# A change to a kernel

A Trainium2 kernel in raw Bass. Each change is traced through the code before it is run; then its result is given, and at the end why.

## The inputs

From the reference program:

~~~python
kernel_name = 'mk_prb_d2_jaxref_r8_79cd21'
~~~

The reference program's inputs, by name, type and shape:

~~~text
L0_attn_hidden_states: float32 [4, 1024, 128]
L0_attn_Wq: float32 [128, 1024]
L0_attn_bq: float32 [1024]
L0_attn_Wk: float32 [128, 1024]
L0_attn_bk: float32 [1024]
L0_attn_Wv: float32 [128, 1024]
L0_attn_bv: float32 [1024]
L0_attn_Wb: float32 [128, 16]
L0_attn_bb: float32 [16]
L0_attn_Wfd: float32 [128, 16]
L0_attn_bfd: float32 [16]
L0_attn_fast_decay_bias: float32 [16]
L0_attn_Wsd: float32 [128, 16]
L0_attn_bsd: float32 [16]
L0_attn_slow_decay_bias: float32 [16]
L0_attn_Wfg: float32 [128, 16]
L0_attn_bfg: float32 [16]
L0_attn_Wsg: float32 [128, 16]
L0_attn_bsg: float32 [16]
L0_attn_Wg: float32 [128, 1024]
L0_attn_bg: float32 [1024]
L0_attn_onorm_w: float32 [64]
L0_attn_Wo: float32 [1024, 128]
L0_attn_bo: float32 [128]
L0_attn_resonance_flux: float32 []
L0_ffn_w_gate: float32 [352, 128]
L0_ffn_w_up: float32 [352, 128]
L0_ffn_w_down: float32 [128, 352]
L1_attn_y: float32 [2, 256, 128]
L1_attn_Wq: float32 [128, 128]
L1_attn_Wk: float32 [128, 128]
L1_attn_Wv: float32 [128, 128]
L1_attn_Wp: float32 [128, 128]
L1_attn_bp: float32 [128]
L1_ffn_Wg: float32 [128, 8]
L1_ffn_bg: float32 [8]
L1_ffn_W1: float32 [8, 128, 512]
L1_ffn_b1: float32 [8, 512]
L1_ffn_W2: float32 [8, 512, 128]
L1_ffn_b2: float32 [8, 128]
~~~

## The kernel

This version passes the check below. Parts that the changes do not touch are left out, as marked.

~~~python
from contextlib import ExitStack
import concourse.bass as bass
import numpy as np
from concourse import mybir
F32 = mybir.dt.float32
BF16 = mybir.dt.bfloat16
ALU = mybir.AluOpType
ACT = mybir.ActivationFunctionType
AX = mybir.AxisListType.X
ds = bass.ds
P = 128
D = 128
B, L = 4, 1024
T = B * L // P
H0, DK = 16, 64
HD = H0 * DK
INNER = 352
BLOCK = 16
# ... lines 19 to 33 left out
TIES_DOWN = 1.0 - 2.0 ** -22
class Count:
    def __init__(self, eng, sem, per=0):
        self.eng, self.sem, self.per, self.base, self.n = eng, sem, per, 0, 0
# ... lines 38 to 42 left out
    def link(self, ins):
        self.done(ins)
        self.eng.wait_ge(self.sem, self.base + self.n)
    def end(self):
        assert self.n == self.per, (self.n, self.per)
def layer_kernel(nc, a, out):
    ctx = ExitStack()
    with ctx:
# ... lines 51 to 71 left out
        qk_s = nc.dram_tensor("qk_s", (2, 3, P, B * L), BF16, kind="Internal").ap()
        banks = ctx.enter_context(nc.psum_tensor("banks", [P, 8 * 512], F32))
        bank = [banks[:, 512 * n:512 * n + 512] for n in range(8)]
# ... lines 75 to 92 left out
        fc = sb("fc", [P, T * D], scope=s1)
        xn = sb("xn", [P, T, D], scope=s1)
        xq = sb("xq", [P, T, D], scope=s1)
        fa = sb("fa", [P, T * D], scope=s1)
        above_fa = sb("above_fa", [P, T * D], scope=s1)
        fsc = sb("fsc", [P, 2, T * D // BLOCK], scope=s1)
        NW = 6 * P + INNER
        wraw = sb("wraw", [P, NW], scope=s1)
        wqt = sb("wqt", [P, NW], scope=s1)
# ... lines 102 to 104 left out
        silu_g = sb("silu_g", [P, 2, INNER], scope=s1)
        hid = sb("hid", [P, 2, INNER], scope=s1)
        hq = sb("hq", [P, 2, INNER], scope=s1)
        hqT = sb("hqT", [P, 2, 3, P], scope=s1)
        fc_top = fc[:, T * D - NW:T * D]
# ... lines 110 to 193 left out
        S = sb("S", [P, DK, DK], scope=s3)
# ... lines 195 to 254 left out
        earlier = sb("earlier", [P, P], scope=sP)
# ... lines 256 to 292 left out
        wq_done = sem("wq_done")
        wt_done = sem("wt_done")
        wT_done = sem("wT_done")
        xq_done = sem("xq_done")
# ... lines 297 to 302 left out
        hsign_done = sem("hsign_done")
        v_ffn = sem("v_ffn")
        hq_done = sem("hq_done")
        h_turned = sem("h_turned")
        hT_done = sem("hT_done")
        down_done = sem("down_done")
        ffn_added = sem("ffn_added")
# ... lines 310 to 312 left out
        p_sq_q = ffn_added
# ... lines 314 to 320 left out
        p_stored = [sem(f"p_stored{n}") for n in range(2)] + [hq_done, h_turned]
        res_out, res_in = hT_done, down_done
        prj_sems = p_stored[2:4] + [res_out, res_in, ffn_added]
# ... lines 324 to 428 left out
        ln_sems = [hsign_done, wq_done, wt_done, wT_done, xq_done, ld, ld1, sign_done, v_ffn]
# ... lines 430 to 439 left out
        def end_phase(eng):
            phases[eng] = phases.get(eng, 0) + 5
            eng.drain().then_inc(phase, 1)
            eng.wait_ge(phase, phases[eng])
        def tile(buf, i):
            return buf[:, i, :] if isinstance(i, int) else buf[:, ds(i, 1), :].rearrange("p a d -> p (a d)")
        def layernorm(dve, c, src, dst, turned, layer):
            tot, mean, rstd = stats[:, 0, :], stats[:, 1, :], stats[:, 2, :]
            c.link(dve.tensor_reduce(tot, src[:, :, :], AX, ALU.add))
            c.link(dve.tensor_scalar(mean, tot, 1.0 / D, None, ALU.mult))
            c.link(dve.tensor_tensor(dst[:, :, :], src[:, :, :], mean.unsqueeze(2).to_broadcast([P, T, D]), ALU.subtract))
            sq = turned[:, :].rearrange("p (t d) -> p t d", d=D)
            c.link(dve.tensor_tensor(sq, dst[:, :, :], dst[:, :, :], ALU.mult))
            c.link(dve.tensor_reduce(tot, sq, AX, ALU.add))
            dve.tensor_scalar(mean, tot, 1.0 / D, LN_EPS, ALU.mult, ALU.add).then_inc(var_done, 1)
            dve.wait_ge(std_done, layer + 1)
            c.link(dve.reciprocal(rstd, tot))
            c.link(dve.tensor_tensor(dst[:, :, :], dst[:, :, :], rstd.unsqueeze(2).to_broadcast([P, T, D]), ALU.mult))
        FP = T // 2
        gate2, up2 = (banks[:, 512 * n:512 * n + 1024].rearrange("p (y w) -> p y w", y=2)[:, :, 0:INNER] for n in (1, 3))
        down2 = banks[:, 512 * 6:512 * 8].rearrange("p (y w) -> p y w", y=2)[:, :, 0:D]
        turn2 = banks[:, 512 * 6:512 * 8].rearrange("p (y w) -> p y w", y=2)[:, :, P:4 * P]
        STEPS1 = B * H1 // 2
        A_UNITS = [(t, c) for t in range(TB) for c in ((1, 0) if t >= 4 else (0,))]
        B_UNITS = [(j, c) for j in range(TB) for c in ((0, 1) if j < 4 else (1,))]
        UNITS, LAG = len(A_UNITS), 3
        def schedule(s):
            for k in range(UNITS):
                if k == 2:
                    yield "m", s - 1, 0
                if k == 3:
                    yield "t", s - 3, 0
                yield "a", s, k
                if k < LAG:
                    yield "b", s - 2, UNITS - LAG + k
                else:
                    yield "b", s - 1, k - LAG
                if k >= UNITS - TB:
                    yield "v", s - 2, k - (UNITS - TB)
        program = [x for s in range(STEPS1 + 3) for x in schedule(s) if 0 <= x[1] < STEPS1]
        ring = [x for x in program if x[0] in "amb"]
        place = {x: n for n, x in enumerate(ring)}
        def slot(x):
            return place[x] % 3
        def slot_of(x):
            return banks[:, 1024 * slot(x):1024 * slot(x) + 1024].rearrange("p (e w) -> p e w", e=2)
        def wait_slot(eng, x):
            if place[x] >= 3:
                kind, s, k = ring[place[x] - 3]
                if kind == "a":
                    eng.wait_ge(a_read, UNITS * s + k + 1)
                elif kind == "m":
                    eng.wait_ge(m_read, s + 1)
                else:
                    eng.wait_ge(b_read, UNITS * s + k + 1)
        def a_width(k):
            t, c = A_UNITS[k]
            return min(512, (t + 1) * P - 512 * c)
        def b_span(k):
            j, c = B_UNITS[k]
# ... lines 500 to 521 stand in the diff
        tb = inv_mem[:, PT * SUB * SUB:2 * PT * SUB * SUB].rearrange("p (t n) -> p t n", t=PT)
        tt = inv_mem[:, 2 * PT * SUB * SUB:3 * PT * SUB * SUB].rearrange("p (t n) -> p t n", t=PT)
        iprod = inv_mem[:, 3 * PT * SUB * SUB:3 * PT * SUB * SUB + PT * (SUB - 1) * (SUB - 1)]
        PART_AT = 2
        INVERSE = ((1, 2, 3), (4, 5, 6), (7, 8), (9,), (10,), (11,), (12,), (13,), (14,), (15,))
        GROUPS = 4 * T
        MASKS, ZERO_AT = 9, 22
        TILE_IN = 16 * (6 + 3 * NB)
        def first(k):
            return k // 4 % TB == 0
        def later(k):
            return sum(not first(j) for j in range(k + 1))
        def heads(k):
            g = k % 4
            return [(m, 4 * g + m, slice(64 * (m % 2), 64 * (m % 2) + 64), m // 2) for m in range(4)]
        def inverse_of(k, lv):
            if lv == 0:
                return xc0[:, k // 4 % 2, 4 * (k % 4):4 * (k % 4) + 4, :]
            return (xc1, xc2, tw)[lv - 1][:, k % 2, :, :]
        def slot4(k):
            return bank[4 * (k % 2):4 * (k % 2) + 4]
        HALVES = (slice(0, 64), slice(64, 128))
        def quarters(lv):
            return [(0, HALVES[0], HALVES[1])] if lv == LEVELS - 1 else [(b, HALVES[b], HALVES[b]) for b in range(2)]
        def products(k, lv, b):
            at = (0, 0, 256)[lv]
            return slot4(k)[3 - b if lv == 0 else b][:, at:at + 4 * (SUB << lv)]
        def updates(k, lv, b):
            at = (64, 128, 0)[lv]
            return slot4(k)[3 - b if lv == 0 else b][:, at:at + 4 * (SUB << lv)]
        def span4(k, first_bank, banks_):
            at = 512 * (4 * (k % 2) + first_bank)
            return banks[:, at:at + 512 * banks_]
        def chunk_sync(sp):
            pj = proj_s.rearrange("(t p) n -> t p n", p=P)
            def load_part(c):
                for n in range(2):
                    sp.wait_ge(nblk_out[n], 16 * (PT // 2) * (c + 1))
                for j in range(NB):
                    q, part_ = j // 2, slice(SUB * (j % 2), SUB * (j % 2) + SUB)
                    for t in range(PT):
                        sp.dma_start(nb[j:P:NB, t, :].rearrange("h (s o) -> h s o", o=SUB), nblk_s[PT * c + t, q, part_, :, part_].rearrange("s h o -> h s o")).then_inc(nb_in, 16)
            def store_part(c):
                sp.wait_ge(inv_set, 2 * c + 2)
                for kind, src in ((0, tb), (1, tt)):
                    sp.dma_start(blk_s[PT * c:PT * c + PT, kind, :, :, :, :].rearrange("t h j s o -> (h j) t (s o)"), src).then_inc(inv_out, 16)
# ... lines 568 to 591 left out
            for e in range(2):
                for k, src in enumerate((gates_s[H0 + e:2 * H0:2, :], gates_s[2 * H0 + e:3 * H0:2, :], vnorm_s[e:H0:2, :])):
                    for b in range(B):
                        sp.dma_start(bd[64 * e:64 * e + 64, k, b, :], src[:, b * L:b * L + L].rearrange("h (c o) -> h c o", c=TB)).then_inc(bd_in, 16)
# ... lines 596 to 624 left out
            for e in range(2):
                for k, src in enumerate((gam[:, 0], gam[:, 1], cend[:, 0], cend[:, 1])):
                    sp.dma_start(cf_s[e, k].rearrange("g j t o -> (g j) (t o)"), src[64 * e:64 * e + 64].rearrange("p t o -> p (t o)")).then_inc(gate_out, 16)
# ... lines 628 to 668 left out
        def chunk_pool(pool):
# ... lines 670 to 703 left out
            def bound_step(t):
# ... lines 705 to 707 left out
                bs.link(pool.tensor_tensor(bt[:, :, :, :], old, bd[:, 0:2, :, t].unsqueeze(2).to_broadcast([P, 2, 3, B]), ALU.mult))
                bs.link(pool.tensor_tensor(bt[:, :, 2, :], bt[:, :, 2, :], bd[:, 2, :, t].unsqueeze(1).to_broadcast([P, 2, B]), ALU.add))
# ... lines 710 to 733 left out
            def scale_values(k):
# ... lines 735 to 738 left out
                pool.tensor_tensor(nycv[:, k % 2, :, P:2 * P].rearrange("p h (m v) -> p h m v", m=2),
                                  cf[:, i % 2, 32:64].rearrange("p (m h) -> p h m", m=2)[:, 4 * g:4 * g + 4, :].unsqueeze(3).to_broadcast([P, 4, 2, DK]),
                                  qkv_t[:, i % 2, 2 * HD + 256 * g:2 * HD + 256 * g + 256].rearrange("p (h v) -> p h v", v=DK).unsqueeze(2).to_broadcast([P, 4, 2, DK]),
# ... lines 742 to 1035 left out
        def chunk_dve(dve, seq):
# ... lines 1037 to 1040 left out
            for t in range(SUB):
                w = 2 + t
                src, dst = cc[:, t % 2], cc[:, (t + 1) % 2]
                fd_, sd_ = (gu[:, k, :, t].unsqueeze(2).to_broadcast([P, T, w]) for k in range(2))
                fg_, sg_ = (gu[:, k, :, t].unsqueeze(2).to_broadcast([P, T, w + 1]) for k in (2, 3))
                seq.link(dve.tensor_tensor(ca[:, 0, :, 0:w], src[:, 0, :, 0:w], fd_, ALU.mult))
                seq.link(dve.tensor_tensor(ca[:, 1, :, 0:w], src[:, 1, :, 0:w], sd_, ALU.mult))
                seq.link(dve.scalar_tensor_tensor(out=dst[:, 0, :, 0:w], in0=ca[:, 1, :, 0:w], scalar=rf_c[:, 0:1], in1=ca[:, 0, :, 0:w], op0=ALU.mult, op1=ALU.add))
                seq.link(dve.scalar_tensor_tensor(out=dst[:, 1, :, 0:w], in0=ca[:, 0, :, 0:w], scalar=rf_c[:, 0:1], in1=ca[:, 1, :, 0:w], op0=ALU.mult, op1=ALU.add))
                seq.link(dve.tensor_copy(dst[:, :, :, w], one_rf[:, 0:1].unsqueeze(2).to_broadcast([P, 2, T])))
                seq.link(dve.tensor_tensor(ca[:, 0, :, 0:w + 1], dst[:, 0, :, 0:w + 1], fg_, ALU.mult))
                seq.link(dve.tensor_tensor(ca[:, 1, :, 0:w + 1], dst[:, 1, :, 0:w + 1], sg_, ALU.mult))
# ... lines 1053 to 1059 left out
            def inverse_row(c, s_):
# ... lines 1061 to 1063 left out
                seq.link(dve.tensor_tensor(pr, lower_[:, :, s_, 0:s_].unsqueeze(2).to_broadcast(sh), rows[:, :, 0:s_, 0:s_].rearrange("p t j k -> p t k j"), ALU.mult))
# ... lines 1065 to 1086 left out
            for j in range(NB):
                for m in range(2):
# ... lines 1089 to 1094 left out
                    seq.link(dve.tensor_tensor(ca[:, 0, :, 0:SUB], prev[0], pv[:, j, :, 2 * m].unsqueeze(2).to_broadcast(wide), ALU.mult))
                    seq.link(dve.tensor_tensor(ca[:, 1, :, 0:SUB], prev[1], pv[:, j, :, 2 * m + 1].unsqueeze(2).to_broadcast(wide), ALU.mult))
# ... lines 1097 to 1111 left out
            seq.link(dve.tensor_tensor(own, pq[:, 0:NB - 1, :, :].rearrange("p j t q -> p j (t q)"), bmask[:, 1:NB].unsqueeze(2).to_broadcast([P, NB - 1, 4 * T]), ALU.mult))
            seq.link(dve.tensor_reduce(flat, own.rearrange("p j n -> p n j"), AX, ALU.add))
            seq.link(dve.tensor_scalar(yp[:, :, 0:4:3], yp[:, :, 0:4:3], bmask[:, 0:1], None, ALU.add))
            for m in range(2):
                seq.link(dve.tensor_tensor(ca[:, 0, :, 0:SUB], glc[:, :, 0, :], yp[:, :, m].unsqueeze(2).to_broadcast(wide), ALU.mult))
                seq.link(dve.tensor_tensor(ca[:, 1, :, 0:SUB], glc[:, :, 1, :], yp[:, :, 2 + m].unsqueeze(2).to_broadcast(wide), ALU.mult))
# ... lines 1118 to 1123 left out
            def keep_scores(k):
# ... lines 1125 to 1128 left out
                dve.tensor_tensor(stk[:, k % 2, :, 0:P].rearrange("p (k e) t -> p e k t", e=2),
                                  span4(k, 0, 2).rearrange("p (e k w t) -> p e k w t", e=2, w=2, t=P)[:, :, :, 1, :],
                                  umask[:, :].unsqueeze(1).unsqueeze(1).to_broadcast([P, 2, 2, P]), ALU.mult).then_inc(st_set, 1)
# ... lines 1132 to 1140 left out
            def keep_update(k, lv):
# ... lines 1142 to 1150 left out
                for out_, rows, right in quarters(lv):
# ... lines 1152 to 1154 left out
                    else:
                        last = dve.scalar_tensor_tensor(out=inverse_of(k, lv + 1)[right, :, 0:w], in0=inverse_of(k, lv)[right, :, :], scalar=halves[right, lv, 0:1],
                                                        in1=new_, op0=ALU.mult, op1=ALU.subtract)
# ... lines 1158 to 1176 left out
            def new_state(k, step):
# ... lines 1178 to 1181 left out
                if step == 0:
                    dve.wait_ge(z_mm, k + 1)
                if k == 0 and step == 0:
                    dve.wait_ge(pc_in, 32)
                if i % TB == TB - 1:
                    if step == 2:
# ... lines 1188 to 1193 left out
                if step == 0:
                    ch.link(dve.tensor_tensor(zs[:, :, :], st, zz, ALU.add))
                if step < 2:
                    ch.link(dve.tensor_tensor(za[:, step], zv[:, :, step:step + 1, :].to_broadcast(sh), pcv[:, :, :, step:step + 1].to_broadcast(sh), ALU.mult))
# ... lines 1198 to 1202 left out
            def put_output(k, step):
# ... lines 1204 to 1207 left out
                if step == 0:
# ... lines 1209 to 1211 left out
                for e in (0, 1) if step == 0 else ():
                    oq = bk[2 + e][:, 256:512].rearrange("p (h m v) -> p h m v", m=2, v=DK)
                    gm_ = cf[:, n, 0:32].rearrange("p (m h) -> p h m", m=2)[:, 4 * g + e:4 * g + 4:2, :].unsqueeze(3).to_broadcast([P, 2, 2, DK])
                    ch.link(dve.tensor_tensor(oa[:, e:4:2, :, :], oq, gm_, ALU.mult))
                if step == 0:
# ... lines 1217 to 1220 left out
            def check_bound():
# ... lines 1222 to 1226 left out
                for j in range(2):
                    seq.link(dve.tensor_tensor(bh[:, j], cols3[:, :, j, :], bnx[:, :, j].unsqueeze(1).to_broadcast(wide4), ALU.mult))
# ... lines 1229 to 1274 left out
        def capped(eng):
            eng.wait_ge(flag_set, 1)
            flag = eng.value_load(capped_flag[0:1, 0:1], min_val=0, max_val=1)
            return eng.If(flag > 0)
        @block.sync
        def _(sp):
# ... lines 1281 to 1284 left out
            for m, w in enumerate(("w_gate", "w_up")):
                for c in range(3):
                    rows = min(P, INNER - P * c)
                    sp.dma_start(wraw[0:rows, (3 * m + c) * P:(3 * m + c + 1) * P],
                                 a[w][P * c:P * c + rows, :]).then_inc(ld1, 16)
            sp.dma_start(wraw[:, 6 * P:NW], a["w_down"]).then_inc(ld1, 16)
# ... lines 1291 to 1325 left out
            with capped(sp):
                sp.dma_start(rf_col[:, :], a["rf"].partition_broadcast(P)).then_inc(ld3, 16)
                for j in range(2):
                    for b in range(B):
                        p0 = j * B * H0 + b * H0
                        for buf, kind in ((gdec, 1 + j), (gout, 3 + j)):
                            sp.dma_start(buf[p0:p0 + H0, :], gates_s[kind * H0:kind * H0 + H0, b * L:b * L + L]).then_inc(ld3, 16)
# ... lines 1333 to 1351 left out
            for dst, src in ((wq1, a["W1q"]), (wk1, a["W1k"])):
                sp.dma_start(dst[:, :].rearrange("p (h d) -> p h d", d=D1), src.rearrange("p r (e c) -> p (r e) c", e=2)[:, :, 0:D1]).then_inc(ld5, 16)
# ... lines 1354 to 1369 left out
            sp.dma_start(xs_s.rearrange("(t p) d -> p t d", p=P), zero_t[:, :].unsqueeze(1).to_broadcast([P, NT, D])).then_inc(zero_out, 16)
# ... lines 1371 to 1376 left out
            def load_pairs(r, some=range(12)):
# ... lines 1378 to 1380 left out
                for e in range(2):
                    for m in range(6):
                        if 6 * e + m not in some:
                            continue
                        rows = slice(64 * e + D1 * m, 64 * e + D1 * m + D1)
                        for z, level, dst in ((0, of_q[m], q_parts[rows, n, :, :]), (1, of_k[m], k_parts[rows, n, :, :])):
                            src = qk_s[z, level, :, b * L:b * L + L].rearrange("(h d) t -> d h t", d=D1)
                            h = 4 * (r % 4) + e
                            sp.dma_start(dst, src[:, h:h + 3:2, :]).then_inc(qk_in[n], 16)
            sp.wait_ge(xs_out, 16 * T)
            for j in range(NT + 6):
                if j < NT and j % 2 == 0:
                    if j >= 8:
                        sp.wait_ge(xt_mm, j - 6)
                    w = min(2, NT - j)
                    sp.dma_start(xst[:, j // 2 % 4, 0:w, :], xs_t[j:j + w].rearrange("a p d -> p a d")).then_inc(xs_in[j // 2 % 4], 16)
                if j >= 6:
                    sp.wait_ge(y_set, j - 5)
                    sp.dma_start(ys_t[j - 6], ysb[:, (j - 6) % 4, :]).then_inc(y_out[(j - 6) % 4], 16)
                if j == 8:
                    for n in range(4):
                        sp.wait_ge(parts_out[n], 96)
                    sp.wait_ge(qk_init, 10)
                if 8 <= j < 20:
                    load_pairs(0, [j - 8])
            load_pairs(1)
            for r in range(2, STEPS1 // 2):
                load_pairs(r)
            ov = out.rearrange("(t p) d -> p t d", p=P)
            for i in range(T // 4):
                sp.wait_ge(pr_added, i + 1)
                sp.dma_start(ov[:, 4 * i:4 * i + 4, :], res[:, 4 * i:4 * i + 4, :]).then_inc(out_stored, 16)
            sp.wait_ge(out_stored, 16 * (T // 4))
        @block.gpsimd
        def _(pool):
            pool.memset(wraw[:, :], 0.0).then_inc(const_set, 1)
            pool.memset(ident[:, :], 0.0).then_inc(const_set, 1)
            pool.memset(ones_row[:, :], 1.0).then_inc(const_set, 1)
            pool.wait_ge(const_set, 3)
            pool.affine_select(out=ident[:, :], in_=ident[:, :], compare_op=ALU.not_equal, fill=1.0, base=0,
                               pattern=[[-1, P]], channel_multiplier=1).then_inc(const_set, 1)
            pool.memset(ones3[:, :], 1.0).then_inc(bias_set, 1)
            pool.wait_ge(xq_done, 1)
            pool.memset(bias3[:, :], 0.0).then_inc(bias_set, 1)
            pool.wait_ge(ld2, 144)
            split = Count(pool, bias_split)
            split.link(pool.tensor_copy(bias_h[:, 0, :], bias_p[:, :]))
            split.link(pool.tensor_tensor(bias_r[:, 0, :], bias_p[:, :], bias_h[:, 0, :], ALU.subtract))
# ... lines 1429 to 1434 stand in the diff
            for i in range(T + 1):
                if i >= 1:
                    pool.wait_ge(v_prj, i + 1)
                    pool.tensor_tensor(prj_f[:, i - 1, H0:2 * H0], prj_f[:, i - 1, H0:2 * H0], sb_tok[:, i - 1, :], ALU.mult).then_inc(p_sq, 1)
                if i < T:
                    pool.wait_ge(p_silu, 8 * i + 6)
                    if i:
                        pool.wait_ge(p_red, 3 * i)
                    x = prj[:, i % 4, 2 * HD:3 * HD]
                    pool.tensor_tensor(prj_sq[:, 2, :], x, x, ALU.mult).then_inc(p_sq, 1)
            pool.wait_ge(p_silu, 8 * T)
            pool.memset(gl[:, 0:3 * T // 4, :, :], 0.0).then_inc(cc_set, 1)
            pool.wait_ge(p_red, 3 * T)
            pool.memset(gl[:, 3 * T // 4:T, :, :], 0.0).then_inc(cc_set, 1)
            end_phase(pool)
            chunk_pool(pool)
            with capped(pool):
                pool.memset(mix[:, :], 0.0).then_inc(swap_set, 1)
                for n, off in enumerate((64, -64)):
                    pool.wait_ge(swap_set, n + 1)
                    pool.affine_select(out=mix[:, :], in_=mix[:, :], compare_op=ALU.not_equal, fill=1.0, base=off,
                                       pattern=[[-1, P]], channel_multiplier=1).then_inc(swap_set, 1)
                mv = mem_s.rearrange("(b t) (h d) -> b h t d", b=B, h=H0)
                with pool.Fori(0, L // (2 * STEPS)) as i:
                    for n in range(2):
                        pool.wait_ge(stepped[n], i + 1)
                        for b in range(B):
                            pool.dma_start(mv[b, :, ds(i * (2 * STEPS) + n * STEPS, STEPS), :], obuf[b * H0:b * H0 + H0, n, :, :])\
                                .then_inc(o_stored[n], 16)
                for n in range(2):
                    pool.wait_ge(o_stored[n], L // (2 * STEPS) * 64)
            end_phase(pool)
            for x in again:
                pool.sem_clear(x).then_inc(cleared, 1)
            pool.wait_ge(cleared, len(prj_sems) + len(again))
            pool.drain()
            for i in range(T):
                pool.wait_ge(om_in[i % 3], 32 * (i // 3 + 1))
                if i >= 2:
                    pool.wait_ge(og_set, i - 1)
                pool.tensor_tensor(gated[:, i % 2, :], om[:, i % 3, 0, :], om[:, i % 3, 1, :], ALU.mult).then_inc(o_gated, 1)
                if 4 <= i < 8:
                    pool.memset(q_parts[:, i % 2, i // 2 % 2, :], 0.0).then_inc(qk_init, 1)
                elif 8 <= i < 12:
                    pool.memset(k_parts[:, i % 2, i // 2 % 2, :], 0.0).then_inc(qk_init, 1)
                elif 12 <= i < 14:
# ... lines 1481 to 1502 left out
            for s in range(STEPS1):
                for j in range(TB):
                    pool.wait_ge(b_read, UNITS * s + B_UNITS.index((j, j // 4)) + 1)
                    diagonal = probs[:, s % 2, :, prob_at(j):prob_at(j) + P]
                    pool.affine_select(out=diagonal, in_=diagonal, compare_op=ALU.is_ge, fill=0.0, base=0,
                                       pattern=[[0, 2], [1, P]], channel_multiplier=-1).then_inc(diag_cut, 1)
                for t in range(4 * s, min(4 * s + 4, T)):
                    pool.indirect_dma_start(xnT1[:, P * t:P * t + P], None, ys_s[:, :], bass.IndirectOffsetOnAxis(ap=pos_i[:, t:t + 1], axis=0)).then_inc(g_in, 16)
        @block.tensor
        def _(pe):
            pe.wait_ge(const_set, 4)
            pe.wait_ge(wq_done, 1)
            for n in range(6):
                pe.transpose(bank[n // 3][:, P * (n % 3):P * (n % 3 + 1)], wqt[:, P * n:P * (n + 1)], ident[:, :])
            for c in range(3):
                w = min(P, INNER - P * c)
                last = pe.transpose(bank[2][0:w, P * c:P * (c + 1)], wqt[:, 6 * P + P * c:6 * P + P * c + w], ident[:, :])
            last.then_inc(wt_done, 1)
            pe.wait_ge(wT_done, 3)
            def turn_x(p):
                if p == 0:
                    pe.wait_ge(xq_done, 1)
                pe.wait_ge(xT_done, 2 * p)
                for y in range(2):
                    pe.transpose(bank[0][:, P * y:P * y + P], xn[:, 2 * p + y, :], ident[:, :])
                for y in range(2):
                    last = pe.transpose(bank[0][:, 2 * P + P * y:3 * P + P * y], xq[:, 2 * p + y, :], ident[:, :])
                last.then_inc(x_turned, 1)
            def gate_up(p):
                pe.wait_ge(xT_done, 2 * p + 2)
                if p:
                    pe.wait_ge(hid_done, p)
                for n in range(2):
                    for y in range(2):
                        last = pe.matmul(bank[1 + y + 2 * n][:, 0:INNER], xqT[:, y, :], wguT[:, n, 0:INNER], start=True, stop=True)
                    last.then_inc(gu_done, 1)
            def gate_logits(p):
                if p == 0:
                    pe.wait_ge(ld2, 144)
                else:
                    pe.wait_ge(g_raw, 2 * p)
                pe.matmul(bank[5][0:5 * H0, 0:2 * P], wgate[:, :], xnT[:, 2 * P * p:2 * P * p + 2 * P], start=True, stop=True)
                for y in range(2):
                    at = 2 * P + H0 * y
                    last = pe.matmul(bank[5][:, at:at + H0], xnT[:, 2 * P * p + P * y:2 * P * p + P * y + P], wgate[:, 0:H0], start=True, stop=True)
                last.then_inc(g_mm, 1)
            def turn_hidden(p):
                pe.wait_ge(hq_done, p + 1)
                pe.wait_ge(hT_done, 2 * p)
                for y in range(2):
                    for c in range(3):
                        w = min(P, INNER - P * c)
                        last = pe.transpose(bank[6 + y][0:w, P + P * c:2 * P + P * c], hq[:, y, P * c:P * c + w], ident[:, :])
                last.then_inc(h_turned, 1)
            def down(p):
                pe.wait_ge(hT_done, 2 * p + 2)
                pe.wait_ge(ffn_added, p)
                for y in range(2):
                    for c in range(3):
                        w = min(P, INNER - P * c)
                        last = pe.matmul(bank[6 + y][:, 0:D], hqT[0:w, y, c, :], wdT[0:w, c, :], start=(c == 0), stop=(c == 2))
                last.then_inc(down_done, 1)
            turn_x(0)
            gate_up(0)
            turn_x(1)
            gate_logits(0)
            for p in range(FP + 1):
                if p >= 1:
                    turn_hidden(p - 1)
                if p + 1 < FP:
                    gate_up(p + 1)
                if p >= 1:
                    down(p - 1)
                if p + 2 < FP:
                    turn_x(p + 2)
                if p + 1 < FP:
                    gate_logits(p + 1)
            end_phase(pe)
            pe.wait_ge(bias_in, 16)
            for i in range(T):
                for n in range(8):
                    if i:
                        pe.wait_ge(p_silu, 8 * (i - 1) + n + 1)
                    pe.matmul(bank[n], xnT[:, P * i:P * i + P], wproj[:, 512 * n:512 * n + 512], start=True, stop=False)
                    pe.matmul(bank[n], ones3[:, :], bias3[:, 512 * n:512 * n + 512], start=False, stop=True).then_inc(p_mm, 1)
            pe.wait_ge(p_var, 2)
            for t in range(T):
                if t % 4 == 0:
                    pe.wait_ge(p_silu, 8 * (T - 1) + t // 4 + 1)
                if t == T - 4:
                    pe.wait_ge(p_var, 4)
                last = pe.transpose(bank[t // 4][0:H0, P * (t % 4):P * (t % 4) + P], vv[:, t, :], ident[:, :])
                if t % 4 == 3:
                    last.then_inc(vv_turned, 1)
            end_phase(pe)
            chunk_pe(pe)
            with capped(pe):
                pe.wait_ge(r_ready, 1)
                with pe.Fori(0, L // (2 * STEPS)) as i:
                    for s in range(2 * STEPS):
                        pe.wait_ge(updated, 2 * STEPS * i + s + 1)
                        for n in range(8):
                            last = pe.matmul(bank[n], mix[:, :], Snew[:, 512 * n:512 * n + 512], start=True, stop=True)
                        last.then_inc(mixed, 1)
                        if s % STEPS == STEPS - 1:
                            n = s // STEPS
# ... lines 1609 to 1779 left out
        def _(act):
# ... lines 1781 to 1787 left out
            act.copy(wdT[0:INNER - 2 * P, 2, :], bank[2][0:INNER - 2 * P, 2 * P:3 * P]).then_inc(wT_done, 1)
# ... lines 1789 to 1797 left out
            def keep_hidden(p):
                act.wait_ge(h_turned, p + 1)
                act.wait_ge(down_done, p)
                act.copy(hqT[:, :, 0:2, :], turn2[:, :, 0:2 * P].rearrange("p y (c w) -> p y c w", c=2)).then_inc(hT_done, 1)
                act.copy(hqT[0:INNER - 2 * P, :, 2, :], turn2[0:INNER - 2 * P, :, 2 * P:3 * P]).then_inc(hT_done, 1)
# ... lines 1803 to 1810 left out
            for p in range(FP + 1):
                if p >= 1:
                    keep_hidden(p - 1)
                if p + 1 < FP:
                    gate(p + 1)
                if p + 2 < FP:
                    keep_x(p + 2)
                if p + 1 < FP:
                    keep_logits(p + 1)
                if p == FP - 2:
                    act.wait_ge(g_raw, 2 * FP)
# ... lines 1822 to 1853 left out
            with capped(act):
                with act.Fori(0, L // (2 * STEPS)) as i:
                    for s in range(2 * STEPS):
# ... lines 1857 to 1862 left out
                        act.activation(S[:, :, :].rearrange("p k v -> p (k v)"), banks[:, :], ACT.Copy, scale=cap[:, 5:6]).then_inc(state_set, 1)
            end_phase(act)
            for i in range(T + 7):
# ... lines 1866 to 1870 left out
                if 1 <= i <= T:
                    j = i - 1
                    act.wait_ge(o_var, j + 1)
                    act.activation(orn[:, j % 2, :], orn[:, j % 2, :], ACT.Sqrt, bias=on_eps[:, 0:1], scale=1.0 / DK).then_inc(o_std, 1)
# ... lines 1875 to 1917 left out
                        act.wait_ge(parts_out[y % 4], 48)
                    act.copy(parts[:, y % 4, 0, :], banks[:, 1024 * (y % 4):1024 * (y % 4) + 1024]).then_inc(hi_set, 1)
                if y:
                    act.wait_ge(rest_set, y)
                    act.copy(parts[:, (y - 1) % 4, 1, :], rest[:, (y - 1) % 2, :]).then_inc(mid_set, 1)
            def turn_slots(j):
                act.wait_ge(xt_mm, j + 1)
                if j >= 2:
                    act.wait_ge(h_mm, j - 1)
                act.copy(xsT[:, j % 2, :], bank[j % 2][:, 0:P]).then_inc(xt_set, 1)
            for n in range(4):
                act.wait_ge(parts_out[n], 96)
            turn_slots(0)
            for k in range(NT):
                if k + 1 < NT:
                    turn_slots(k + 1)
                if k >= 2:
                    act.wait_ge(e_mm, k - 1)
                act.wait_ge(h_mm, k + 1)
                for c in range(4):
                    act.activation(hT1[:, k % 2, c, :], bank[2 + k % 2][:, P * c:P * c + P], ACT.Silu, bias=wt[:, k % 3, 2 * HID + c:2 * HID + c + 1]).then_inc(h_silu, 1)
            for n in range(4):
                act.wait_ge(y_out[n], 16 * len(range(n, NT, 4)))
            for kind, s, k in program:
                if kind == "b":
                    if k == 0 and s >= 2:
                        act.wait_ge(av2_mm, s - 1)
                    first, end = b_span(k)
                    j = B_UNITS[k][0]
                    at, w = prob_at(j) + first - P * j, end - first
                    act.wait_ge(b_mm, UNITS * s + k + 1)
                    act.activation(probs[:, s % 2, :, at:at + w], slot_of((kind, s, k))[:, :, 0:w], ACT.Exp, scale=D1 ** -0.5).then_inc(b_read, 1)
                elif kind == "m" and s >= 2:
                    keep_values(s - 2)
            for s in range(STEPS1 - 2, STEPS1):
                keep_values(s)
            for g in range(T // 4):
                act.wait_ge(o1_turned, g + 1)
                if g >= 2:
                    act.wait_ge(pr_mm, g - 1)
                act.copy(oT1[:, g % 2, :], bank[g % 2]).then_inc(o1T_set, 1)
        @block.vector
        def _(dve):
            seq = Count(dve, v_seq)
            dve.wait_ge(ld, 64)
# ... lines 1963 to 1972 stand in the diff
                dve.wait_ge(silu_done, p + 1)
                dve.wait_ge(gu_done, 2 * p + 2)
                dve.tensor_tensor(hid[:, :, :], silu_g[:, :, :], up2, ALU.mult).then_inc(hid_done, 1)
            def add_down(p):
                dve.wait_ge(down_done, p + 1)
                dve.tensor_tensor(res[:, 2 * p:2 * p + 2, :], res[:, 2 * p:2 * p + 2, :], down2, ALU.add).then_inc(ffn_added, 1)
# ... lines 1979 to 1991 stand in the diff
                    dve.wait_ge(g_raw, 2 * FP)
                    dve.tensor_tensor(sb_tok[:, :, :], sb_tok[:, :, :], beta_row[:, 0:2 * H0:2].unsqueeze(1).to_broadcast([P, T, H0]), ALU.add).then_inc(b_summed, 1)
                    dve.wait_ge(ld2, 144)
                    dve.tensor_tensor(bgate[:, 2:3], bgate[:, 0:1], bgate[:, 1:2], ALU.add).then_inc(g_bias, 1)
            add_down(FP - 1)
            end_phase(dve)
            for lv in range(LEVELS):
                q = P // (2 * SUB << lv)
                seq.link(dve.tensor_reduce(half4[:, :, 0:q], ident[:, :].rearrange("p (q a t) -> p a q t", q=q, a=2), AX, ALU.add))
                seq.link(dve.tensor_reduce(halves[:, lv, :], half4[:, :, 0:q], AX, ALU.add))
            seq.link(dve.tensor_reduce(bmask[:, :], ident[:, :].rearrange("p (h j) -> p j h", j=NB), AX, ALU.add))
            dve.wait_ge(ld2, 144)
            dve.scalar_tensor_tensor(out=rf_abs[:, :], in0=rf_c[:, :], scalar=-1.0, in1=rf_c[:, :], op0=ALU.mult, op1=ALU.max).then_inc(rf_set, 1)
            seq.link(dve.tensor_scalar(one_rf[:, :], rf_c[:, :], 1.0, None, ALU.add))
            dve.memset(prj_eps[:, :], 1e-6).then_inc(bias_set, 1)
            dve.wait_ge(bias_set, 3)
            dve.wait_ge(sb_root, 1)
            prc = Count(dve, v_prj)
            dve.wait_ge(cleared, len(prj_sems))
            prc.link(dve.tensor_copy(prj_f[:, :, 2 * H0:3 * H0], sb_tok[:, :, :]))
            pv_ = Count(dve, p_var)
            for i in range(T + 1):
                if i == T - 2:
                    dve.wait_ge(p_red, 3 * (T - 4))
                    for _ in range(2):
                        pv_.link(dve.tensor_tensor(vv[:, 0:T - 4, :], vv[:, 0:T - 4, :], sb_tok[:, 0:T - 4, :], ALU.mult))
                if i >= 1:
                    dve.wait_ge(p_std, i)
                    prc.link(dve.reciprocal(prj_f[:, i - 1, 0:2 * H0], prj_n[:, (i - 1) % 2, 1, :]))
                if i < T:
                    dve.wait_ge(p_sq_q, 2 * i + 1)
                    dve.tensor_reduce(prj_n[:, i % 2, 0, 0:H0], prj_sq[:, 0, :].rearrange("p (h d) -> p h d", d=DK), AX, ALU.add).then_inc(p_red, 1)
                if i >= 1:
                    t = i - 1
                    dve.wait_ge(p_sq, 2 * i)
                    qkv3 = prj[:, t % 4, 0:3 * HD].rearrange("p (h d) -> p h d", d=DK)
                    dve.tensor_tensor(qkv3, qkv3, prj_f[:, t, :].unsqueeze(2).to_broadcast([P, 3 * H0, DK]), ALU.mult).then_inc(p_normed, 1)
                if i < T:
                    for w, dst in ((1, prj_n[:, i % 2, 0, H0:2 * H0]), (2, vv[:, i, :])):
                        if w == 1:
                            dve.wait_ge(p_sq_q, 2 * i + 2)
                        else:
                            dve.wait_ge(p_sq, 2 * i + 1)
                        dve.tensor_reduce(dst, prj_sq[:, w, :].rearrange("p (h d) -> p h d", d=DK), AX, ALU.add).then_inc(p_red, 1)
            dve.wait_ge(p_red, 3 * T)
# ... lines 2037 to 2040 left out
            with capped(dve):
# ... lines 2042 to 2051 left out
                with dve.Fori(0, L // (2 * STEPS)) as i:
# ... lines 2053 to 2055 left out
                    for s in range(2 * STEPS):
# ... lines 2057 to 2064 left out
                        rec.link(dve.tensor_tensor(prod[:, :, :], S[:, :, :], k_.unsqueeze(2).to_broadcast([P, DK, DK]), ALU.mult))
                        rec.link(dve.tensor_reduce(small[:, 0, :], prod[:, :, :].rearrange("p k v -> p v k"), AX, ALU.add))
                        rec.link(dve.scalar_tensor_tensor(out=small[:, 1, :], in0=small[:, 0, :], scalar=gcur[:, 1, s:s + 1], in1=v_, op0=ALU.mult, op1=ALU.add))
                        rec.link(dve.tensor_tensor(outer[:, :, :], k_.unsqueeze(2).to_broadcast([P, DK, DK]),
                                                   small[:, 1, :].unsqueeze(1).to_broadcast([P, DK, DK]), ALU.mult))
# ... lines 2070 to 2079 left out
                        rec.link(dve.tensor_tensor(prod[:, :, :], S[:, :, :], q_.unsqueeze(2).to_broadcast([P, DK, DK]), ALU.mult))
# ... lines 2081 to 2092 left out
            oc.link(dve.tensor_tensor(res[:, :, :], res[:, :, :], bout.unsqueeze(1).to_broadcast([P, T, D]), ALU.add))
            for i in range(T + 3):
# ... lines 2095 to 2100 left out
                if 1 <= i <= T:
# ... lines 2102 to 2107 left out
                    dve.tensor_tensor(og[:, y, :].rearrange("p (h d) -> p h d", d=DK), gated[:, y, :].rearrange("p (h d) -> p h d", d=DK),
                                      orn[:, y, :].unsqueeze(2).to_broadcast([P, H0, DK]), ALU.mult).then_inc(og_set, 1)
# ... lines 2110 to 2120 left out
            for g in range(T // 4):
                four = xn1[:, 4 * g:4 * g + 4, :]
                dve.tensor_tensor(four, four, stats[:, 2, 4 * g:4 * g + 4].unsqueeze(2).to_broadcast([P, 4, D]), ALU.mult).then_inc(norm_done, 1)
            dve.wait_ge(mask_set, 10)
            dve.wait_ge(ld6, 48)
            for g in range(T // 4):
# ... lines 2127 to 2130 left out
                dve.tensor_tensor(logit[:, 4 * g:4 * g + 4, :], v_ps[:, :, D:D + E1], bg1[:, :].unsqueeze(1).to_broadcast([P, 4, E1]), ALU.add).then_inc(v_set, 1)
# ... lines 2132 to 2136 left out
            dve.tensor_tensor(rt[:, 0, :, :], logit[:, :, :], top.unsqueeze(2).to_broadcast(wide), ALU.subtract).then_inc(r_ready1, 1)
# ... lines 2138 to 2141 left out
            seq.link(dve.tensor_tensor(share, share, rs[:, 0, :].unsqueeze(2).to_broadcast(wide), ALU.mult))
            seq.link(dve.tensor_reduce(top_w[:, :], share, AX, ALU.max))
            best, cand = rt[:, 0, :, :], rt[:, 2, :, :]
            numbers = number[:, 0:E1].unsqueeze(1).to_broadcast(wide)
            seq.link(dve.tensor_tensor(best, share, top_w[:, :].unsqueeze(2).to_broadcast(wide), ALU.is_ge))
            seq.link(dve.scalar_tensor_tensor(out=cand, in0=numbers, scalar=-float(E1), in1=best, op0=ALU.add, op1=ALU.mult))
            seq.link(dve.tensor_reduce(rs[:, 1, :], cand, AX, ALU.min))
            dve.scalar_tensor_tensor(out=best, in0=numbers, scalar=-float(E1), in1=rs[:, 1, :].unsqueeze(2).to_broadcast(wide),
# ... lines 2150 to 2155 left out
            for step in (1, 2, 4, 8, 16):
                seq.link(dve.tensor_tensor(scan[:, 1 - y, PAD:PAD + T, :], scan[:, y, PAD:PAD + T, :], scan[:, y, PAD - step:PAD - step + T, :], ALU.add))
# ... lines 2158 to 2161 left out
            seq.link(dve.tensor_tensor(by_e, count.unsqueeze(2).to_broadcast([P, E1, T]), times_p[:, :].unsqueeze(1).to_broadcast([P, E1, T]), ALU.is_gt))
# ... lines 2163 to 2165 left out
            for step in (1, 2, 4):
                seq.link(dve.tensor_tensor(escan[:, 1 - y, EP:EP + E1], escan[:, y, EP:EP + E1], escan[:, y, EP - step:EP - step + E1], ALU.add))
# ... lines 2168 to 2171 left out
            seq.link(dve.tensor_tensor(rank[:, :, :], rank[:, :, :], start_e[:, :].unsqueeze(1).to_broadcast(wide), ALU.add))
# ... lines 2173 to 2175 left out
            seq.link(dve.tensor_tensor(full[:, :, :], end_e.unsqueeze(1).to_broadcast([P, NT, E1]), number[:, :].unsqueeze(2).to_broadcast([P, NT, E1]), ALU.is_le))
# ... lines 2177 to 2179 left out
            for y in range(2 * B):
# ... lines 2181 to 2183 left out
                dve.tensor_tensor(rest[:, y % 2, :], banks[:, 1024 * (y % 4):1024 * (y % 4) + 1024], parts[:, y % 4, 0, :], ALU.subtract).then_inc(rest_set, 1)
                dve.wait_ge(mid_set, y + 1)
                dve.tensor_tensor(parts[:, y % 4, 2, :], rest[:, y % 2, :], parts[:, y % 4, 1, :], ALU.subtract).then_inc(lo_set, 1)
# ... lines 2187 to 2199 left out
            seq.link(dve.tensor_tensor(res[:, :, :], res[:, :, :], bp1[:, :].unsqueeze(1).to_broadcast([P, T, D]), ALU.add))
# ... lines 2201 to 2214 left out
            def split_maxima(s):
# ... lines 2216 to 2223 left out
                onc.link(dve.tensor_tensor(mx_rest[:, :, :], top, at[0], ALU.subtract))
                onc.link(dve.tensor_copy(at[1], mx_rest[:, :, :]))
                dve.tensor_tensor(at[2], mx_rest[:, :, :], at[1], ALU.subtract).then_inc(max_split, 1)
            for kind, s, k in program:
# ... lines 2228 to 2233 left out
                elif kind == "m":
# ... lines 2235 to 2237 left out
                    dve.tensor_tensor(q_less[:, s % 2, :], q_parts[:, (s // 2) % 2, s % 2, :], slot_of((kind, s, k)).rearrange("p e w -> p (e w)"), ALU.subtract).then_inc(m_read, 1)
                elif kind == "t":
# ... lines 2240 to 2243 left out
                    dve.tensor_tensor(o_all[:, b * TB:b * TB + TB, 2 * D1 * p:2 * D1 * p + 2 * D1].rearrange("p t (e d) -> p t e d", d=D1), o_ps[:, :, :, 0:D1],
                                      inv_o[:, :, :].unsqueeze(3).to_broadcast([P, TB, 2, D1]), ALU.mult).then_inc(o_norm, 1)
# ... lines 2246 to 2304 left out
~~~

## The check

Each version is built for the chip and then run in the instruction-level simulator with its race detector on. The run must end, and the outputs must be finite and agree with the reference within bounds. A version can fail by a data race, a semaphore race, a deadlock, NaN or inf, wrong values, a read of memory that it has not written, or a refusal by the build. The simulator fills memory that was never written with NaN and refuses most reads of bytes that still belong to an earlier tile.

## Change 1, to the kernel above

~~~diff
--- before.py
+++ after.py
@@ -500,22 +500,28 @@
             return max(P * j, 512 * c), 512 * c + 512
         def prob_at(j):
             return sum(TB - x for x in range(j)) * P
-        def quantize(dve, c, src, n, y, step, sc, dst, before_last):
+        def round_blocks(dve, c, src, n, y, step, sc):
             def blocks(x):
                 return x.rearrange("p (n k) -> p n k", k=BLOCK)
-            def spread(x):
-                return x.unsqueeze(2).to_broadcast([P, n, BLOCK])
             scale, inv = sc[:, 0, 0:n], sc[:, 1, 0:n]
             c.link(dve.tensor_reduce(scale, blocks(src), AX, ALU.max, apply_absolute_value=True))
             c.link(dve.tensor_scalar(scale, scale, 1.0 / 6.0, 1e-12, ALU.mult, ALU.max))
             c.link(dve.reciprocal(inv, scale))
-            c.link(dve.scalar_tensor_tensor(out=blocks(y), in0=blocks(src), scalar=TIES_DOWN, in1=spread(inv), op0=ALU.mult, op1=ALU.mult))
+            c.link(dve.scalar_tensor_tensor(out=blocks(y), in0=blocks(src), scalar=TIES_DOWN, in1=inv.unsqueeze(2).to_broadcast([P, n, BLOCK]), op0=ALU.mult, op1=ALU.mult))
             c.link(dve.tensor_scalar(step.bitcast(I32), y.bitcast(I32), EXPONENT, None, ALU.bitwise_and))
             c.link(dve.tensor_scalar(step, step, 1.0, ROUNDER, ALU.max, ALU.mult))
             c.link(dve.tensor_tensor(y, y, step, ALU.add))
-            c.link(dve.tensor_tensor(y, y, step, ALU.subtract))
-            before_last()
-            return dve.tensor_tensor(blocks(dst), blocks(y), spread(scale), ALU.mult)
+            return dve.tensor_tensor(y, y, step, ALU.subtract)
+        def scaled(eng, y, n, sc, dst):
+            def blocks(x):
+                return x.rearrange("p (n k) -> p n k", k=BLOCK)
+            return eng.tensor_tensor(blocks(dst), blocks(y), sc[:, 0, 0:n].unsqueeze(2).to_broadcast([P, n, BLOCK]), ALU.mult)
+        PAIR = 2 * INNER
+        NPB = PAIR // BLOCK
+        def pair_of(buf, p):
+            return buf[:, PAIR * (p % 2):PAIR * (p % 2) + PAIR]
+        def scales_of(p):
+            return fsc[:, :, NPB * (p % 2):NPB * (p % 2) + NPB]
         PT = T // 8
         inv_mem = res[:, :, :].rearrange("p t d -> p (t d)")
         nb = inv_mem[:, 0:PT * SUB * SUB].rearrange("p (t n) -> p t n", t=PT)
@@ -1429,6 +1435,10 @@
             split.link(pool.tensor_copy(bias_h[:, 1, :], bias_r[:, 0, :]))
             split.link(pool.tensor_tensor(bias_r[:, 1, :], bias_r[:, 0, :], bias_h[:, 1, :], ALU.subtract))
             split.done(pool.tensor_copy(bias_h[:, 2, :], bias_r[:, 1, :]))
+            for p in range(FP):
+                pool.wait_ge(hsign_done, p + 1)
+                pool.wait_ge(h_turned, p)
+                scaled(pool, pair_of(fa, p), NPB, scales_of(p), hq[:, :, :].rearrange("p y w -> p (y w)")).then_inc(hq_done, 1)
             end_phase(pool)
             for x in prj_sems:
                 pool.sem_clear(x).then_inc(cleared, 1)
@@ -1963,10 +1973,12 @@
             layernorm(dve, seq, res, xn, xnT, 0)
             dve.tensor_copy(stats[:, 3, 0:1], stats[:, 2, 0:1]).then_inc(norm_done, 1)
             xf = xn[:, :, :].rearrange("p t d -> p (t d)")
-            quantize(dve, seq, xf, T * D // BLOCK, fa[:, :], fc[:, :], fsc, xq[:, :, :].rearrange("p t d -> p (t d)"), lambda: None).then_inc(xq_done, 1)
+            seq.link(round_blocks(dve, seq, xf, T * D // BLOCK, fa[:, :], fc[:, :], fsc))
+            scaled(dve, fa[:, :], T * D // BLOCK, fsc, xq[:, :, :].rearrange("p t d -> p (t d)")).then_inc(xq_done, 1)
             dve.wait_ge(ld1, 112)
             dve.wait_ge(xq_done, 1)
-            quantize(dve, seq, wraw[:, :], NW // BLOCK, fa[:, 0:NW], fc_top, fsc, wqt[:, :], lambda: None).then_inc(wq_done, 1)
+            seq.link(round_blocks(dve, seq, wraw[:, :], NW // BLOCK, fa[:, 0:NW], fc_top, fsc))
+            scaled(dve, fa[:, 0:NW], NW // BLOCK, fsc, wqt[:, :]).then_inc(wq_done, 1)
             dve.wait_ge(wq_done, 1)
             ffn = Count(dve, v_ffn)
             def hidden(p):
@@ -1979,13 +1991,11 @@
             hidden(0)
             for p in range(FP):
                 dve.wait_ge(hid_done, p + 1)
-                dve.wait_ge(hq_done, p)
-                def before_last():
-                    if p:
-                        add_down(p - 1)
-                    dve.wait_ge(h_turned, p)
-                quantize(dve, ffn, hid[:, :, :].rearrange("p y w -> p (y w)"), 2 * INNER // BLOCK, fa[:, 0:2 * INNER], fc_top[:, 0:2 * INNER],
-                         fsc, hq[:, :, :].rearrange("p y w -> p (y w)"), before_last).then_inc(hq_done, 1)
+                if p >= 2:
+                    dve.wait_ge(hq_done, p - 1)
+                round_blocks(dve, ffn, hid[:, :, :].rearrange("p y w -> p (y w)"), NPB, pair_of(fa, p), fc_top[:, 0:PAIR], scales_of(p)).then_inc(hsign_done, 1)
+                if p:
+                    add_down(p - 1)
                 if p + 1 < FP:
                     hidden(p + 1)
                 if p == FP - 2:
~~~

### Trace

1. The diff, hunk by hunk.
 - Hunk 1: `quantize` is split into `round_blocks` (all but the final product) and `scaled` (the final product, on a given engine). New are `PAIR = 2 * INNER` = 704, `NPB` = 44, `pair_of` and `scales_of`, which index by `p % 2`.
 - Hunk 2: the Pool queue gains FP = 16 trips, waiting on `hsign_done` and `h_turned`, reading `fa` and `fsc`, writing `hq`, and incrementing `hq_done`.
 - Hunk 3: the `xq` and `wqt` quantizations become a linked `round_blocks` followed by `scaled` on the Vector queue.
 - Hunk 4: the hidden quantization on the Vector queue ends at the subtract, which increments `hsign_done`. `wait_ge(hq_done, p)` becomes `wait_ge(hq_done, p - 1)` for p >= 2. The `h_turned` wait moves to Pool.

2. Arithmetic and shapes of hunk 1. The sequence reduce, scale, reciprocal, multiply, mask, step, add, subtract, product is unchanged. `pair_of(fa, 0)` is columns 0:704 and `pair_of(fa, 1)` is 704:1408, inside `fa`'s T*D = 4096. `scales_of(0)` is 0:44 and `scales_of(1)` is 44:88 in `fsc`'s last dimension of 256. `sc[:, 0, 0:n]` with n = 44 fits the sliced [P, 2, 44] view. `fc_top[:, 0:PAIR]` is the old `2 * INNER` span. The broadcast to [P, 44, 16] covers 704 elements, and `hq` flattened is 2*352 = 704. The values are therefore computed as before.

3. Hunk 3. The old code linked the subtract through `c.link` inside `quantize`; now `seq.link(round_blocks(...))` links it outside. The count on `v_seq` is eight per call both ways. `scaled` then reads linked `fa` and `fsc`. For the second call, `dve.wait_ge(xq_done, 1)` precedes reuse of `fa` and `fsc`, and `dve.wait_ge(wq_done, 1)` precedes the first hidden round. Nothing changes here.

4. Does Pool see finished `fa` and scales? The writer of the final value is the subtract carrying `.then_inc(hsign_done, 1)`. Scale was written and linked seven operations earlier. Pool trip p waits for `hsign_done >= p + 1`. At p = 0 it needs 1, at p = 7 it needs 8, at p = 15 it needs 16, and the Vector loop gives exactly one per trip. The read is ordered by `pool.wait_ge(hsign_done, p + 1)`.

5. Can the Vector queue overwrite a half that Pool still reads? Round 0 and round 1 use opposite halves with no wait. Round 2 reuses half 0 after `hq_done >= 1`, which is Pool trip 0 done. Round 7 waits for 6, meaning trip 5, the last user of half 1. Round 15 waits for 14, meaning trip 13. `hq_done` has one producer now, so each value names one trip. Scale halves follow the same parity. The line `dve.wait_ge(hq_done, p - 1)` is exactly strong enough.

6. Can Pool overwrite `hq` while TensorE reads it? `turn_hidden(p)` waits for `hq_done >= p + 1`, transposes all six pieces, and increments `h_turned` on the last. Trip p writes `hq` after `h_turned >= p`, so trip 1 follows the transposes of pair 0 and trip 15 those of pair 14. TensorE matmuls complete in program order, so the increment covers all six. Ordered.

7. What else did the old Vector wait on `hq_done >= p` protect? First, `hid`: its reads in round p are the reduce and the `scalar_tensor_tensor`, both linked before the subtract is issued, so `hidden(p + 1)` cannot overtake them. Second, `fc_top`, still a single buffer: the unlinked subtract of round p reads `step`, and round p + 1 writes it at its fifth operation. Is that write able to overtake the read? Both are on the Vector queue, which the Trainium skill's PSUM page calls strict FIFO. That alone is issue order. Between them stand `hidden(p + 1)` with `dve.wait_ge(hid_done, p + 2)`, then four linked operations, each waited for to completion. The Trainium skill's VectorE page says that its unsafe case is a read after a write, removed by one intervening operation. This is a write after a read with several operations and waits between. It closes by those waits.

8. Does the subtract's own result go to a Vector reader unlinked? After it come `add_down(p - 1)`, which touches `res` and `down2`, and `hidden(p + 1)`, which touches `hid`, `silu_g` and `up2`. None touches `fa`. The next `fa` write is the other half. No stale read arises.

9. Is there a deadlock? Pool reaches the loop after `xq_done >= 1`, `ld2 >= 144` and the bias split. TensorE already needs `ld2 >= 144` in `gate_logits(0)` before its loop, so that load cannot depend on the loop. Trip by trip:
 - p = 0: Vector rounds pair 0 (`hsign_done` 1) and enters `hidden(1)`, needing `gu_done` 4; TensorE trip 0 issues `gate_up(1)`, which needs `hid_done` 1, present.
 - p = 1: Vector rounds pair 1, then `add_down(0)` needs `down_done` 1. TensorE trip 1 needs `hq_done` 1, given by Pool trip 0 independently of Vector. `gate_up(2)` needs `hid_done` 2, present; `down(0)` needs `hT_done` 2 from ScalarE.
 - p = 8: `add_down(7)` needs `down_done` 8, hence `hq_done` 8 from Pool trip 7, which needs `hsign_done` 8 and `h_turned` 7, both earlier.
 - p = 15: Vector rounds pair 15 and ends with `add_down(15)`; Pool trip 15 needs `hsign_done` 16 and `h_turned` 15, and TensorE trip 16 uses it.
 No cycle appears.

10. Semaphore reuse. `hq_done` and `h_turned` sit in `p_stored[2:4]`, thus in `prj_sems`, which Pool clears after `end_phase(pool)`. That barrier waits for all five engines' drains, so all increments and waits precede. `hsign_done` is now left at 16. It is in `ln_sems` with `wq_done`, `xq_done` and `v_ffn`, which phase 1 also leaves nonzero. The lines that build `again` and map `ln_sems` are left out; no printed line increments or waits on `hsign_done` elsewhere. `v_ffn` ends one lower per trip, and its only printed waits under that name are relative ones from `Count`.

11. Legality on Pool. `scaled` is an fp32 `tensor_tensor` with all operands in SBUF, broadcast on a free dimension, starting at partition 0. Pool cannot touch PSUM, and none is touched. Each core reads and writes its own sixteen partitions. The preceding bias copy writes `bias_h`, which `scaled` does not read.

12. Does the wider `fa` span collide? Columns 0:1120 were already written by the weight quantization after `xq_done`; only 1120:1408 are new in this stretch. `above_fa` is a separate allocation. Aliases created in the left-out allocation lines cannot be decided here, and no printed line names those columns.

13. Weighing. Shapes, values, handshakes and the final drain all hold. The riskiest new access is Pool's late read of `fa` and `fsc` while Vector runs ahead; it is closed by `dve.wait_ge(hq_done, p - 1)` with the two halves. The remaining doubt lies in the left-out reset of `hsign_done` and in possible aliasing of `fa`. The forecast is a pass.

Verdict before the run: it passes the check (chance of passing: 77 in 100).

### Result

The version failed with a data race.

~~~text
PsumBankConflict: PSUM bank conflict (core 0): DVE READ(banks) and the earlier PE WRITE(banks) both use PSUM bank 6, partitions 0-31, and nothing orders them: the earlier instruction is PE instruction #61 and engine DVE is only synchronized with PE instructions through #51.
Prior Instruction I-8473 :  PE Matmult out=[dt.float32@banks_set+3456:[[4096, 96], [1, 128]]] in=[dt.float32@ident_set:[[128, 128], [1, 128]], dt.float32@hq_set+256:[[704, 128], [1, 96]]] start_tensor_calc=True stop_tensor_calc=True is_transpose=True tile_size=(128, 128) tile_position=(0, 0) 
Current Instruction I-39100 : DVE TensorTensor wait:S[down_done]>=1 out=[dt.float32@res_set:[[4096, 128], [1, 256]]] in=[dt.float32@res_set:[[4096, 128], [1, 256]], dt.float32@banks_set+3072:[[4096, 128], [512, 2], [1, 128]]] op=AluOpType.add  update:S[ffn_added]++1
~~~

## Trying a fix

PE #61 is the c = 2, y = 0 transpose of `turn_hidden(1)`: 3456 = 6 * 512 + 384, bank 6. The DVE read at 3072 is `add_down(0)`, waiting only for `down_done` 1. Before the change, Vector ran `add_down(p - 1)` in `before_last`, ahead of the product that incremented `hq_done`; hence `turn_hidden(p)` followed that read. Now Pool's `scaled(...).then_inc(hq_done, 1)` follows only `hsign_done` and `h_turned`, so PE may transpose pair 1 before or during `add_down(0)`. `down(p)` waits for `ffn_added`, but after the transposes. A repair can order `turn_hidden(p)` after `ffn_added >= p`. PE is the place: it owns the bank write, and Pool's product need not wait. ScalarE's `keep_hidden(p)` reads the same banks and is ordered too, through `h_turned`.

~~~diff
--- before.py
+++ after.py
@@ -1559,4 +1559,5 @@
             def turn_hidden(p):
                 pe.wait_ge(hq_done, p + 1)
+                pe.wait_ge(ffn_added, p)
                 pe.wait_ge(hT_done, 2 * p)
                 for y in range(2):
~~~

Each transpose of pair p now follows the read of banks 6 and 7 by `add_down(p - 1)`. No cycle arises: that addition needs `down(p - 1)`, issued one PE trip earlier, and round p, whose `gate_up(p)` is earlier still. `ffn_added` reaches p before trip p + 1 needs it, and p = 0 waits for nothing. The remaining risk is a second fault that this one hid, in the left-out handling of `hsign_done` or memory shared with the wider `fa`; it seems modest. Chance of passing: 87 in 100.

The patched version passed the check.

The run confirms that the added wait removes the conflict and shows no second fault; the patched version was not run on a chip. It cures the fault. The overlaps it forbids, those of `turn_hidden(p)` and, through `h_turned`, of `keep_hidden(p)` with `add_down(p - 1)`, are themselves conflicts, and the rounding ahead on the Vector queue and the final product on Pool stay. The same wait before Pool's product would also order it. The forecast's "`ffn_added` reaches p before trip p + 1 needs it" is not guaranteed: PE may have to wait there.

## Why change 1 failed

Two engines that touch one PSUM bank in the same partitions need an order between them, even on disjoint columns. `turn2` takes its columns from P on, `down2` its columns 0:D. Before the change, `pe.wait_ge(hq_done, p + 1)` supplied that order.

A run on the chip can go wrong if the accesses overlap: the Trainium skill's PSUM page has a TensorE write and a VectorE read on one bank and quadrant raise `PSUM_COLLISION`, disjoint columns included, with mostly wrong read data (not run).

The trace in hindsight. Step 1's account of hunk 4 leaves out that `add_down(p - 1)`, which ran before the increment of `hq_done`, now runs after the increment of `hsign_done`. Step 7 asked what the removed wait on `hq_done` had protected, but listed only `hid` and `fc_top`. It never asked what `before_last()` ordered. Step 6 checked `turn_hidden` only for `hq`, and step 8 named `down2` without its bank. The definitions of `down2` and `turn2`, both on `banks[:, 512 * 6:512 * 8]`, beside the late `ffn_added` wait in `down`, would have shown the conflict.

Smaller errors: step 9 calls Pool trip 0 independent of Vector, though it waits for `hsign_done` 1. Step 4's finished scale is six operations before the subtract, not seven. Step 13's claim that the handshakes all hold is false for banks 6 and 7.

To carry over. When the last operation of a sequence moves to another engine with its semaphore increment, list every earlier access on the old queue that the increment also ordered. Check those in PSUM by bank and quadrant, not by columns, and those in SBUF by the bytes they touch.
